# Start-up of the token-bias preload into the embedding buffer, and the order of the vector engine's early preparation work

A Trainium2 kernel in raw Bass, reviewed for correctness before it was run.

## The reference

~~~python
import numpy as np
import jax
import jax.numpy as jnp
def _softmax(x, axis=-1):
    return jax.nn.softmax(x, axis=axis)
def _gelu(x):
    return jax.nn.gelu(x, approximate=True)
def _silu(x):
    return jax.nn.silu(x)
def _sigmoid(x):
    return jax.nn.sigmoid(x)
def _layernorm(x, axis=-1, eps=1e-05):
    m = jnp.mean(x, axis=axis, keepdims=True)
    v = jnp.var(x, axis=axis, keepdims=True)
    return (x - m) / jnp.sqrt(v + eps)
def _scatter_add(tgt, idx, src, axis=0):
    return tgt.at[idx].add(src)
def _segment_sum(src, seg, n):
    return jax.ops.segment_sum(src, seg, n)
kernel_name = 'mk_lm_tower_d1_tok_ids1024_r4_20980b'
def setup_inputs(seed: int=0):
    np.random.seed(seed)
    _w = jnp.asarray
    def _rec_inputs():
        import jax
        import jax.numpy as jnp
        _rk = jax.random.key(seed)
        x = jax.random.randint(jax.random.fold_in(_rk, 1), (8, 2048), 0, 12564, jnp.int32)
        return x
    x = _rec_inputs()
    def _L0_tok_setup():
        import jax, jax.numpy as jnp
        import numpy as np
        VOCAB = 50257
        NUM_DIM = 256
        BATCH = 4
        SEQ = 1024
        key = jax.random.key(seed)
        k_tok, k_w, k_b = jax.random.split(key, 3)
        tokens = jax.random.randint(k_tok, (BATCH, SEQ), 0, VOCAB)
        weight = jax.random.normal(k_w, (NUM_DIM, VOCAB), dtype=jnp.float32) * 0.02
        bias = jax.random.normal(k_b, (NUM_DIM,), dtype=jnp.float32) * 0.02
        return {'tokens': tokens, 'weight': weight, 'bias': bias}
    _L0_tok_all = _L0_tok_setup()
    _L0_tok_in = {k: v for k, v in _L0_tok_all.items() if k in ('weight', 'bias')}
    del _L0_tok_all
    def _L0_attn_setup():
        import jax, jax.numpy as jnp
        import numpy as np
        D = 256
        N = 64
        EPS = 1e-06
        key = jax.random.key(seed)
        ks = jax.random.split(key, 10)
        sD = 1.0 / np.sqrt(D)
        sN = 1.0 / np.sqrt(N)
        x = jax.random.normal(ks[0], (8, 1024, D), dtype=jnp.float32)
        A_log = jax.random.normal(ks[1], (N,), dtype=jnp.float32)
        WB = jax.random.uniform(ks[2], (N, D), jnp.float32, -sD, sD)
        bB = jax.random.uniform(ks[3], (N,), jnp.float32, -sD, sD)
        WC = jax.random.uniform(ks[4], (N, D), jnp.float32, -sD, sD)
        bC = jax.random.uniform(ks[5], (N,), jnp.float32, -sD, sD)
        Wd = jax.random.uniform(ks[6], (1, D), jnp.float32, -sD, sD)
        bd = jax.random.uniform(ks[7], (1,), jnp.float32, -sD, sD)
        Wo = jax.random.uniform(ks[8], (D, N), jnp.float32, -sN, sN)
        bo = jax.random.uniform(ks[9], (D,), jnp.float32, -sN, sN)
        return {'x': x, 'A_log': A_log, 'WB': WB, 'bB': bB, 'WC': WC, 'bC': bC, 'Wd': Wd, 'bd': bd, 'Wo': Wo, 'bo': bo}
    _L0_attn_all = _L0_attn_setup()
    _L0_attn_in = {k: v for k, v in _L0_attn_all.items() if k in ('A_log', 'WB', 'bB', 'WC', 'bC', 'Wd', 'bd', 'Wo', 'bo')}
    del _L0_attn_all
    def _L0_ffn_setup():
        import jax, jax.numpy as jnp
        import numpy as np
        LN_EPS = 1e-05
        def layer_norm(x, g, b):
            mu = jnp.mean(x, axis=-1, keepdims=True)
            var = jnp.mean(jnp.square(x - mu), axis=-1, keepdims=True)
            return (x - mu) * jax.lax.rsqrt(var + LN_EPS) * g + b
        def ternary_quant(w):
            scale = 1.0 / jnp.clip(jnp.mean(jnp.abs(w)), 1e-05)
            wq = jnp.clip(jnp.round(w * scale), -1.0, 1.0) / scale
            return w + jax.lax.stop_gradient(wq - w)
        key = jax.random.key(seed)
        ks = jax.random.split(key, 3)
        dim, hidden = (256, 1024)
        B, S = (8, 256)
        x = jax.random.normal(ks[0], (B, S, dim), dtype=jnp.float32)
        w1 = jax.random.normal(ks[1], (hidden, dim), dtype=jnp.float32) * 0.02
        w2 = jax.random.normal(ks[2], (dim, hidden), dtype=jnp.float32) * 0.02
        return {'x': x, 'ln1_g': jnp.ones((dim,), jnp.float32), 'ln1_b': jnp.zeros((dim,), jnp.float32), 'w1': w1, 'b1': jnp.zeros((hidden,), jnp.float32), 'ln2_g': jnp.ones((hidden,), jnp.float32), 'ln2_b': jnp.zeros((hidden,), jnp.float32), 'w2': w2, 'b2': jnp.zeros((dim,), jnp.float32)}
    _L0_ffn_all = _L0_ffn_setup()
    _L0_ffn_in = {k: v for k, v in _L0_ffn_all.items() if k in ('ln1_g', 'ln1_b', 'w1', 'b1', 'ln2_g', 'ln2_b', 'w2', 'b2')}
    del _L0_ffn_all
    return {'x': x, 'L0_tok_weight': _L0_tok_in['weight'], 'L0_tok_bias': _L0_tok_in['bias'], 'L0_attn_A_log': _L0_attn_in['A_log'], 'L0_attn_WB': _L0_attn_in['WB'], 'L0_attn_bB': _L0_attn_in['bB'], 'L0_attn_WC': _L0_attn_in['WC'], 'L0_attn_bC': _L0_attn_in['bC'], 'L0_attn_Wd': _L0_attn_in['Wd'], 'L0_attn_bd': _L0_attn_in['bd'], 'L0_attn_Wo': _L0_attn_in['Wo'], 'L0_attn_bo': _L0_attn_in['bo'], 'L0_ffn_ln1_g': _L0_ffn_in['ln1_g'], 'L0_ffn_ln1_b': _L0_ffn_in['ln1_b'], 'L0_ffn_w1': _L0_ffn_in['w1'], 'L0_ffn_b1': _L0_ffn_in['b1'], 'L0_ffn_ln2_g': _L0_ffn_in['ln2_g'], 'L0_ffn_ln2_b': _L0_ffn_in['ln2_b'], 'L0_ffn_w2': _L0_ffn_in['w2'], 'L0_ffn_b2': _L0_ffn_in['b2']}
def reference(x, L0_tok_weight, L0_tok_bias, L0_attn_A_log, L0_attn_WB, L0_attn_bB, L0_attn_WC, L0_attn_bC, L0_attn_Wd, L0_attn_bd, L0_attn_Wo, L0_attn_bo, L0_ffn_ln1_g, L0_ffn_ln1_b, L0_ffn_w1, L0_ffn_b1, L0_ffn_ln2_g, L0_ffn_ln2_b, L0_ffn_w2, L0_ffn_b2):
    import jax
    import jax.numpy as jnp
    def _L0_tok_ref(tokens, weight, bias):
        import jax, jax.numpy as jnp
        import numpy as np
        VOCAB = 50257
        NUM_DIM = 256
        BATCH = 4
        SEQ = 1024
        table = weight.T
        return jnp.take(table, tokens, axis=0) + bias
    def _L0_attn_ref(x, A_log, WB, bB, WC, bC, Wd, bd, Wo, bo):
        import jax, jax.numpy as jnp
        import numpy as np
        D = 256
        N = 64
        EPS = 1e-06
        A = -jax.nn.softplus(A_log)
        B_t = jnp.einsum('bld,nd->bln', x, WB) + bB
        _C_proj = jnp.einsum('bld,nd->bln', x, WC) + bC
        Delta = jax.nn.softplus(jnp.einsum('bld,nd->bln', x, Wd) + bd)
        dA = jnp.exp(A * Delta)
        dB = (dA - 1.0) / (A + EPS) * B_t
        conv = jnp.cumprod(dA, axis=1)
        ones = jnp.ones_like(dA[:, :1, :])
        Ct = jnp.concatenate([ones, conv[:, :-1, :]], axis=1)
        z = dB / (Ct + EPS)
        s = jnp.cumsum(z, axis=1)
        X_state = Ct * s
        Y = jnp.einsum('bln,dn->bld', Ct * X_state, Wo) + bo
        return Y
    def _L0_ffn_ref(x, ln1_g, ln1_b, w1, b1, ln2_g, ln2_b, w2, b2):
        import jax, jax.numpy as jnp
        import numpy as np
        LN_EPS = 1e-05
        def layer_norm(x, g, b):
            mu = jnp.mean(x, axis=-1, keepdims=True)
            var = jnp.mean(jnp.square(x - mu), axis=-1, keepdims=True)
            return (x - mu) * jax.lax.rsqrt(var + LN_EPS) * g + b
        def ternary_quant(w):
            scale = 1.0 / jnp.clip(jnp.mean(jnp.abs(w)), 1e-05)
            wq = jnp.clip(jnp.round(w * scale), -1.0, 1.0) / scale
            return w + jax.lax.stop_gradient(wq - w)
        h = layer_norm(x, ln1_g, ln1_b)
        h = jnp.einsum('bsd,hd->bsh', h, ternary_quant(w1)) + b1
        h = jax.nn.gelu(h, approximate=False)
        h = layer_norm(h, ln2_g, ln2_b)
        out = jnp.einsum('bsh,dh->bsd', h, ternary_quant(w2)) + b2
        return out
    h = _L0_tok_ref(x, L0_tok_weight, L0_tok_bias)
    h = h + _L0_attn_ref(_layernorm(h, axis=-1), L0_attn_A_log, L0_attn_WB, L0_attn_bB, L0_attn_WC, L0_attn_bC, L0_attn_Wd, L0_attn_bd, L0_attn_Wo, L0_attn_bo)
    h = h + _L0_ffn_ref(_layernorm(h, axis=-1), L0_ffn_ln1_g, L0_ffn_ln1_b, L0_ffn_w1, L0_ffn_b1, L0_ffn_ln2_g, L0_ffn_ln2_b, L0_ffn_w2, L0_ffn_b2)
    return h
_drawn_inputs = setup_inputs
def setup_inputs(seed=0):
    import zlib
    import numpy as np
    out = dict(_drawn_inputs(seed))
    spreads = {'L0_ffn_ln1_g': (1.0, 0.2),
     'L0_ffn_ln1_b': (0.0, 0.1),
     'L0_ffn_b1': (0.0, 0.1),
     'L0_ffn_ln2_g': (1.0, 0.2),
     'L0_ffn_ln2_b': (0.0, 0.1),
     'L0_ffn_b2': (0.0, 0.1)}
    factors = {'L0_attn_bB': 8.0}
    for name, (base, spread) in spreads.items():
        noise = np.random.default_rng([zlib.crc32(name.encode()), seed]).standard_normal(out[name].shape)
        drawn = base * np.exp(spread * noise) if base else spread * noise
        out[name] = jnp.asarray(drawn.astype(out[name].dtype))
    for name, factor in factors.items():
        out[name] = (out[name] * factor).astype(out[name].dtype)
    return out
~~~

## The kernel before

This version passed the check below.

Parts that the change does not touch are left out, as marked.

~~~python
from contextlib import ExitStack
import concourse.bass as bass
from concourse import mybir
ALU = mybir.AluOpType
ACT = mybir.ActivationFunctionType
AX = mybir.AxisListType
F32 = mybir.dt.float32
F16 = mybir.dt.float16
BF16 = mybir.dt.bfloat16
I32 = mybir.dt.int32
P = 128
D = 256
KD = D // P
N = 64
HID = 1024
KH = HID // P
BATCH, SEQ = 8, 2048
TG = 512
TILES = TG // P
UT = 2 * TILES
CHUNKS = SEQ // TG
PAIRS = BATCH // 2
UNITS = PAIRS * CHUNKS
WO = D + 2
HI_ACT = ((4, 5), (0, 1, 2, 3))
TINY = 8
LN_EPS = 1e-5
EPS = 1e-6
XS = 16.0
US = 32.0
class Unit:
    def __init__(self, pair, k):
        self.n = pair * CHUNKS + k
        self.slot = k % CHUNKS
        self.pair = pair + k // CHUNKS
def zero(x):
    return isinstance(x, int) and x == 0
def schedule(eng, stage):
    stage(0, 0, 9)
    with eng.Fori(0, PAIRS - 1) as pair:
        for k in range(1, CHUNKS + 1):
            stage(pair, k, 9)
    for k in range(1, CHUNKS):
        stage(PAIRS - 1, k, CHUNKS - 1 - k)
def lm_tower(nc, tokens, table, tok_bias, a_log, b_bias, d_bias, proj_w, wo_t, bo, ln1_g, ln1_b, w1_t, b1, ln2_g,
             ln2_b, w2_t, b2, out):
    with ExitStack() as ctx:
        def sb(name, shape, dt=F32):
            return ctx.enter_context(nc.sbuf_tensor(name, shape, dt))
        def ps(name):
            return ctx.enter_context(nc.psum_tensor(name, [P, TG], F32))
        def sem(name):
            return ctx.enter_context(nc.semaphore(name))
# ... lines 54 to 56 left out
        eps_col = sb("eps_col", [P, 1])
        half = sb("half", [P, UT])
        tok_bias_b = sb("tok_bias_b", [P, D])
        bo_b = sb("bo_b", [P, D])
        ones_bf = sb("ones_bf", [P, P], BF16)
# ... lines 62 to 92 left out
        g2_inv = sb("g2_inv", [P, KH])
        idx = sb("idx", [P, CHUNKS, UT], I32)
        E = sb("E", [P, CHUNKS, UT, D])
        st1 = sb("st1", [P, UT, 6])
        mv1 = sb("mv1", [P, UT, 2])
        nm1 = sb("nm1", [P, UT])
        nb1 = sb("nb1", [P, UT])
        rs1 = sb("rs1", [P, UT])
        xn = sb("xn", [P, UT, D])
        xnT = sb("xnT", [P, KD, 2, TG])
        xb = sb("xb", [P, TG])
# ... lines 104 to 116 left out
        G = sb("G", [P, TG])
        st2 = sb("st2", [P, UT, 6])
        mv2 = sb("mv2", [P, UT, 2])
        rs2 = sb("rs2", [P, UT])
        xn2 = sb("xn2", [P, UT, D])
        x_hi = sb("x_hi", [P, 2, KD, TG], F16)
        x_lo = sb("x_lo", [P, 2, KD, TG], F16)
# ... lines 124 to 139 left out
                      for g, k in ((0, KD), (1, KH))]
        scratch = gf[:, 0:4, :].rearrange("p a b -> p (a b)")
        wide = sq[:, 0:2, :].rearrange("p a b -> p (a b)").rearrange("p (k n) -> p k n", k=KH)
        wide2 = sq[:, 2:4, :].rearrange("p a b -> p (a b)").rearrange("p (k n) -> p k n", k=KH)
        T = [ps("T0"), ps("T1")]
        H = [ps("H0"), ps("H1")]
        O = [ps("O0"), ps("O1")]
        X = [ps("X0"), ps("X1")]
        SQ_PS = O[0][:, 300:300 + TILES]
        small_in = sem("small_in")
        w1_in, w2_in = sem("w1_in"), sem("w2_in")
        idx_in = [sem(f"idx_in{c}") for c in range(CHUNKS)]
        bias_in = sem("bias_in")
        bias_laid = [sem(f"bias_laid{c}") for c in range(CHUNKS)]
        gathered = [sem(f"gathered{c}") for c in range(CHUNKS)]
        stored = [sem(f"stored{c}") for c in range(CHUNKS)]
        pool_const = sem("pool_const")
        prep_v = sem("prep_v")
        prep_a = sem("prep_a")
        abs_ps = sem("abs_ps")
        b1_ps = sem("b1_ps")
        bias_ps = sem("bias_ps")
        st1_done = sem("st1_done")
        mv1_done = sem("mv1_done")
        rs1_sum = sem("rs1_sum")
        nm1_done = sem("nm1_done")
        rs1_done = sem("rs1_done")
        nb1_done = sem("nb1_done")
        xn_done = sem("xn_done")
        xt_ps = sem("xt_ps")
        xt_done = sem("xt_done")
        proj_ps = sem("proj_ps")
        xb_done = sem("xb_done")
        bt_done = sem("bt_done")
        xa_done = sem("xa_done")
        delta_done = sem("delta_done")
        carry_done = sem("carry_done")
        dsum_done = sem("dsum_done")
        dA_done = sem("dA_done")
        ct_done = sem("ct_done")
        lc_done = sem("lc_done")
        r0_done = sem("r0_done")
        ct2_done = sem("ct2_done")
        er_done = sem("er_done")
        rn_done = sem("rn_done")
        v_done = sem("v_done")
        z_done = sem("z_done")
        ssum_done = sem("ssum_done")
        g_done = sem("g_done")
        y_ps = sem("y_ps")
        h2_done = sem("h2_done")
        st2_done = sem("st2_done")
        mv2_done = sem("mv2_done")
        rs2_sum = sem("rs2_sum")
        rs2_done = sem("rs2_done")
        xn2_done = sem("xn2_done")
        end_added = sem("end_added")
        x2_ps = sem("x2_ps")
        x_hi_done = sem("x_hi_done")
        x_lo_done = sem("x_lo_done")
        hid_ps = sem("hid_ps")
        gelu_done = sem("gelu_done")
        sq_done = sem("sq_done")
        u_hi_done = sem("u_hi_done")
        u_hi_a = sem("u_hi_a")
        u_done = sem("u_done")
        sq_sum = sem("sq_sum")
        o_ps = sem("o_ps")
        po_done = sem("po_done")
        sq_ps = sem("sq_ps")
        s_sq_done = sem("s_sq_done")
        tiny = sem("tiny")
        fin_q = sem("fin_q")
        out_done = sem("out_done")
        held_v, held_p = sem("held_v"), sem("held_p")
        small = [(a_col, a_log), (bb_col, b_bias), (bd_col, d_bias), (g1_col, ln1_g), (b1n_col, ln1_b),
                 (b1_col, b1), (g2_col, ln2_g), (b2n_col, ln2_b), (wo2, wo_t)]
        rows = [(bo_b, bo), (b2_b, b2)]
        SMALL = 16 * (len(small) + len(rows) + 1)
        block = ctx.enter_context(nc.Block())
        @block.sync
        def _(sp):
            def load_idx(v):
                if not zero(v.pair):
                    sp.wait_ge(gathered[v.slot], v.pair * (16 * UT))
                sp.dma_start(idx[:, v.slot, :], tokens[bass.ds(v.pair * CHUNKS + v.slot, 1), :, :].rearrange(
                    "a p t -> (a p) t")).then_inc(idx_in[v.slot], 16)
            def store(v, g):
                sp.wait_ge(out_done, v.n * UT + (g + 1) * TILES)
                dst = out[bass.ds(v.pair * 2 + g, 1), v.slot * TG:(v.slot + 1) * TG, :].rearrange(
                    "a (t p) d -> p (a t) d", p=P)
                sp.dma_start(dst, E[:, v.slot, g * TILES:(g + 1) * TILES, :]).then_inc(stored[v.slot], 16)
            def lay_bias(v):
                if not zero(v.pair):
                    sp.wait_ge(stored[v.slot], v.pair * 32)
                sp.dma_start(E[:, v.slot, :, :], tok_bias_b[:, :].unsqueeze(1).broadcast_to([P, UT, D])).then_inc(
                    bias_laid[v.slot], 16)
            sp.dma_start(tok_bias_b[:, :], tok_bias.partition_broadcast(P)).then_inc(bias_in, 16)
            for c in range(CHUNKS - 1):
                load_idx(Unit(0, c))
            for dst, src in rows:
                sp.dma_start(dst[:, :], src.partition_broadcast(P)).then_inc(small_in, 16)
            for dst, src in small:
                sp.dma_start(dst[:, :], src).then_inc(small_in, 16)
            sp.dma_start(proj[:, :, :], proj_w.rearrange("(k p) n -> p k n", p=P)).then_inc(small_in, 16)
            sp.wait_ge(bias_in, 16)
            for c in range(1, CHUNKS - 1):
                lay_bias(Unit(0, c))
            def stage(pair, k, left):
                if left >= 3:
                    load_idx(Unit(pair, k + 3))
                if k or not zero(pair):
                    store(Unit(pair, k - 1), 0)
                    store(Unit(pair, k - 1), 1)
                if left >= 3:
                    lay_bias(Unit(pair, k + 3))
            schedule(sp, stage)
            for g in range(2):
                store(Unit(PAIRS - 1, CHUNKS - 1), g)
            for c in range(CHUNKS):
                sp.wait_ge(stored[c], 32 * PAIRS)
        @block.gpsimd
        def _(pool):
            nc.gpsimd.memset(ones[:, :], 1.0).then_inc(pool_const, 1)
            nc.gpsimd.memset(ones_row[:, :], 1.0).then_inc(pool_const, 1)
            nc.gpsimd.memset(half[:, :], -0.5).then_inc(pool_const, 1)
            pool.wait_ge(pool_const, 3)
            nc.gpsimd.affine_select(out=ident[:, :], in_=ones[:, :], pattern=[[-1, P]], compare_op=ALU.is_equal,
                                    fill=0.0, base=0, channel_multiplier=1).then_inc(pool_const, 1)
            def gather(v, tiles=range(UT)):
                pool.wait_ge(idx_in[v.slot], (v.pair + 1) * 16)
                pool.wait_ge(bias_laid[v.slot], (v.pair + 1) * 16)
                pool.sem_inc(held_p, 1)
                for t in tiles:
                    nc.gpsimd.indirect_dma_start(
                        out=E[:, v.slot, t, :], out_offset=None, in_=table,
                        in_offset=bass.IndirectOffsetOnAxis(ap=idx[:, v.slot, t:t + 1], axis=0),
                        compute_op=ALU.add,
                    ).then_inc(gathered[v.slot], 16)
            def add_row(v, row):
                return nc.gpsimd.tensor_tensor(E[:, v.slot, :, :], E[:, v.slot, :, :],
                                               row[:, :].unsqueeze(1).broadcast_to([P, UT, D]), ALU.add)
            def norm1(v):
                if not zero(v.n):
                    pool.wait_ge(xn_done, v.n * 2)
                pool.wait_ge(mv1_done, v.n + 1)
                pool.sem_inc(held_p, 1)
                nc.gpsimd.tensor_scalar(rs1[:, :], mv1[:, :, 1], 1.0, LN_EPS, ALU.mult, ALU.add).then_inc(rs1_sum, 1)
                pool.wait_ge(rs1_sum, v.n + 1)
                nc.gpsimd.tensor_tensor(rs1[:, :], rs1[:, :], half[:, :], ALU.pow).then_inc(rs1_done, 1)
                pool.wait_ge(nm1_done, v.n + 1)
                pool.wait_ge(rs1_done, v.n + 1)
                nc.gpsimd.tensor_tensor(nb1[:, :], nm1[:, :], rs1[:, :], ALU.mult).then_inc(nb1_done, 1)
            def norm2(v):
                pool.wait_ge(mv2_done, v.n + 1)
                pool.sem_inc(held_p, 1)
                nc.gpsimd.tensor_scalar(rs2[:, :], mv2[:, :, 1], 1.0 + LN_EPS, LN_EPS * LN_EPS, ALU.mult,
                                        ALU.add).then_inc(rs2_sum, 1)
                pool.wait_ge(rs2_sum, v.n + 1)
                nc.gpsimd.tensor_tensor(rs2[:, :], rs2[:, :], half[:, :], ALU.pow).then_inc(rs2_done, 1)
            def add_end(v):
                pool.wait_ge(xn2_done, v.n * 2 + 2)
                add_row(v, end_bias_b).then_inc(end_added, 1)
            def sum_squares(n):
                pool.wait_ge(sq_done, n * 4 + 4)
                nc.gpsimd.tensor_tensor(sq4[:, :, :], sq[:, 0:4, :], sq[:, 4:8, :], ALU.add).then_inc(sq_sum, 1)
                pool.wait_ge(sq_sum, n * 3 + 1)
                nc.gpsimd.tensor_tensor(sq4[:, 0:2, :], sq4[:, 0:2, :], sq4[:, 2:4, :], ALU.add).then_inc(sq_sum, 1)
                pool.wait_ge(sq_sum, n * 3 + 2)
                if not zero(n):
                    pool.wait_ge(sq_ps, n)
                nc.gpsimd.tensor_tensor(sq1[:, :], sq4[:, 0, :], sq4[:, 1, :], ALU.add).then_inc(sq_sum, 1)
            def step(n, i, ins):
                ins.then_inc(tiny, 1)
                if i < TINY:
                    pool.wait_ge(tiny, n * TINY + i)
            def hidden_scales(n, g):
                pool.wait_ge(po_done, n * TILES + TILES)
                step(n, 1, nc.gpsimd.tensor_tensor(s_sum[:, :], po[:, g, :, D], po[:, g, :, D + 1], ALU.add))
                pool.sem_inc(held_p, 1)
                step(n, 2, nc.gpsimd.tensor_scalar(s_mean[:, :], s_sum[:, :], -1.0 / HID, None, ALU.mult))
                step(n, 3, nc.gpsimd.tensor_tensor(s_msq[:, :], s_mean[:, :], s_mean[:, :], ALU.mult))
                pool.wait_ge(s_sq_done, n + 1)
                step(n, 4, nc.gpsimd.tensor_tensor(s_var[:, :], s_sq[:, :], s_msq[:, :], ALU.subtract))
                pool.sem_inc(held_p, 1)
                step(n, 5, nc.gpsimd.tensor_scalar(s_var[:, :], s_var[:, :], 0.0, US * US * LN_EPS, ALU.max, ALU.add))
                step(n, 6, nc.gpsimd.tensor_tensor(s_rs[:, :], s_var[:, :], half[:, 0:TILES], ALU.pow))
                if not zero(n):
                    pool.wait_ge(out_done, n * TILES)
                pool.sem_inc(held_p, 1)
                step(n, 7, nc.gpsimd.tensor_scalar(s_alpha[:, :], s_rs[:, :], wscale[:, 1:2], None, ALU.mult))
                step(n, 8, nc.gpsimd.tensor_tensor(s_beta[:, :], s_mean[:, :], s_alpha[:, :], ALU.mult))
            gather(Unit(0, 0))
            gather(Unit(0, 1), range(TILES))
            norm1(Unit(0, 0))
            gather(Unit(0, 1), range(TILES, UT))
            gather(Unit(0, 2))
            norm1(Unit(0, 1))
            norm2(Unit(0, 0))
            pool.wait_ge(prep_v, PREP_STEPS)
            def stage(pair, k, left):
                n = Unit(pair, k).n
                if not zero(n):
                    sum_squares(n * 2 - 1)
                if left >= 2:
                    norm1(Unit(pair, k + 2))
                if not zero(n):
                    hidden_scales(n * 2 - 2, 0)
                add_end(Unit(pair, k))
                if not zero(n):
                    hidden_scales(n * 2 - 1, 1)
                if left >= 1:
                    norm2(Unit(pair, k + 1))
# ... lines 353 to 360 left out
        def _(act):
# ... lines 362 to 461 left out
            def embeddings_to_projections(v):
                return [lambda: normalise1(v, 0), lambda: normalise1(v, 1), lambda: copy_xt(v, 0),
                        lambda: copy_xt(v, 1), lambda: projected(v)]
            first, second = Unit(0, 0), Unit(0, 1)
            normalise1(first, 0)
            normalise1(first, 1)
            copy_xt(first, 0)
            copy_xt(first, 1)
            normalise1(second, 0)
            normalise1(second, 1)
            projected(first)
            softplus_part(first)
            copy_xt(second, 0)
            decay_part(first)
            copy_xt(second, 1)
            projected(second)
            high_x(first, 0)
            def stage(pair, k, left):
                u, after, then = Unit(pair, k), Unit(pair, k + 1), Unit(pair, k + 2)
# ... lines 481 to 545 left out
            schedule(act, stage)
            copy_out(Unit(PAIRS - 1, CHUNKS - 1), 0, 3)
            for t in range(TILES):
                copy_out(Unit(PAIRS - 1, CHUNKS - 1), 1, t)
            copy_squares(UNITS * 2 - 1)
        @block.vector
        def _(dve):
# ... lines 553 to 557 left out
            def stats(v, st, mv, st_done, mv_done):
                for t in range(UT):
                    last = nc.vector.bn_stats(st[:, t, :], E[:, v.slot, t, :])
                last.then_inc(st_done, 1)
                dve.wait_ge(st_done, v.n + 1)
                dve.sem_inc(held_v, 1)
                for t in range(UT):
                    last = nc.vector.bn_aggr(mv[:, t, :], st[:, t, :])
                last.then_inc(mv_done, 1)
            def normalise(v, dst, mv, rs, done):
                for t in range(UT):
                    last = nc.vector.tensor_scalar(dst[:, t, :], E[:, v.slot, t, :], mv[:, t, 0:1], rs[:, t:t + 1],
                                                   ALU.subtract, ALU.mult)
                    if t % TILES == TILES - 1:
                        last.then_inc(done, 1)
            def stats1(v):
                dve.wait_ge(gathered[v.slot], (v.pair + 1) * (16 * UT))
                if not zero(v.n):
                    dve.wait_ge(nb1_done, v.n)
                stats(v, st1, mv1, st1_done, mv1_done)
                dve.wait_ge(mv1_done, v.n + 1)
                nc.vector.tensor_scalar(nm1[:, :], mv1[:, :, 0], -1.0, None, ALU.mult).then_inc(nm1_done, 1)
            def step_sums(v):
                b = v.slot % 2
                dve.wait_ge(xa_done, v.n * 3 + 3)
                if not zero(v.n):
                    dve.wait_ge(dA_done, v.n)
                nc.vector.scalar_tensor_tensor(delta[:, :], xb[:, :], 0.0, xa[:, :], ALU.max, ALU.add).then_inc(delta_done, 1)
                if not zero(v.n):
                    dve.wait_ge(ct_done, v.n)
                if v.slot == 0:
                    nc.vector.memset(dsum[:, b, 0:1], 0.0).then_inc(carry_done, 1)
                else:
                    dve.wait_ge(dsum_done, v.n)
                    nc.vector.tensor_copy(dsum[:, b, 0:1], dsum[:, 1 - b, TG:TG + 1]).then_inc(carry_done, 1)
                dve.wait_ge(delta_done, v.n + 1)
                dve.wait_ge(carry_done, v.n + 1)
                nc.vector.tensor_tensor_scan(dsum[:, b, 1:TG + 1], ones_row[:, :], delta[:, :], dsum[:, b, 0:1],
                                             ALU.mult, ALU.add).then_inc(dsum_done, 1)
            def recurrence(v):
                b = v.slot % 2
                dve.wait_ge(r0_done, v.n + 1)
                nc.vector.scalar_tensor_tensor(er[:, :], ct[:, :], EPS, r0[:, :], ALU.add, ALU.mult).then_inc(er_done, 1)
                dve.wait_ge(er_done, v.n + 1)
                nc.vector.scalar_tensor_tensor(rn[:, :], er[:, :], -2.0, r0[:, :], ALU.add, ALU.mult).then_inc(rn_done, 1)
                dve.wait_ge(rn_done, v.n + 1)
                dve.wait_ge(dA_done, v.n + 1)
                nc.vector.scalar_tensor_tensor(zz[:, :], dA[:, :], -1.0, rn[:, :], ALU.add, ALU.mult).then_inc(v_done, 1)
                dve.wait_ge(v_done, v.n + 1)
                dve.wait_ge(bt_done, v.n * 2 + 2)
                nc.vector.tensor_tensor(zz[:, :], bt[:, :], zz[:, :], ALU.mult).then_inc(z_done, 1)
                dve.wait_ge(z_done, v.n + 1)
                if v.slot:
                    dve.wait_ge(ssum_done, v.n)
                nc.vector.tensor_tensor_scan(ssum[:, b, :], ones_row[:, :], zz[:, :],
                                             ssum[:, 1 - b, TG - 1:TG] if v.slot else 0.0,
                                             ALU.mult, ALU.add).then_inc(ssum_done, 1)
                dve.wait_ge(ssum_done, v.n + 1)
                dve.wait_ge(ct2_done, v.n + 1)
                if not zero(v.n):
                    dve.wait_ge(y_ps, v.n * 4)
                nc.vector.scalar_tensor_tensor(G[:, :], ssum[:, b, :], a_inv[:, :], ct2[:, :], ALU.mult,
                                               ALU.mult).then_inc(g_done, 1)
            def residual(v, q):
                dve.wait_ge(y_ps, v.n * 4 + (q + 1))
                e = E[:, v.slot, 2 * q:2 * q + 2, :].rearrange("p t d -> p (t d)")
                nc.vector.tensor_tensor(e, X[q % 2][:, :], e, ALU.add).then_inc(h2_done, 1)
            def stats2(v):
                dve.wait_ge(h2_done, v.n * 4 + 4)
                stats(v, st2, mv2, st2_done, mv2_done)
            def normalise2(v):
                dve.wait_ge(rs2_done, v.n + 1)
                if not zero(v.n):
                    dve.wait_ge(x2_ps, v.n * 2)
                normalise(v, xn2, mv2, rs2, xn2_done)
            def low_x(v, g):
                n = v.n * 2 + g
                if not zero(v.n):
                    dve.wait_ge(hid_ps, (n - 1) * KH)
                for k in range(KD):
                    dve.wait_ge(x_hi_done, n * 2 + (k + 1))
                    nc.vector.scalar_tensor_tensor(x_lo[:, g, k, :], T[k][:, :], g1_s[:, k:k + 1], x_hi[:, g, k, :],
                                                   ALU.mult, ALU.subtract).then_inc(x_lo_done, 1)
            def finish_first(v, g, t):
                n = v.n * 2 + g
                if t == 0:
                    dve.wait_ge(tiny, n * TINY + TINY)
                    dve.wait_ge(end_added, v.n + 1)
                nc.vector.scalar_tensor_tensor(E[:, v.slot, g * TILES + t, :], colsum_b[:, :], s_beta[:, t:t + 1],
                                               E[:, v.slot, g * TILES + t, :], ALU.mult, ALU.add).then_inc(fin_q, 1)
            def finish_last(v, g, t):
                n = v.n * 2 + g
                dve.wait_ge(fin_q, n * TILES + (t + 1))
                nc.vector.scalar_tensor_tensor(E[:, v.slot, g * TILES + t, :], po[:, g, t, 0:D], s_alpha[:, t:t + 1],
                                               E[:, v.slot, g * TILES + t, :], ALU.mult, ALU.add).then_inc(out_done, 1)
            def finish(v, g):
                for t in range(TILES):
                    finish_first(v, g, t)
                for t in range(TILES):
                    finish_last(v, g, t)
            def split_hidden(v, g, chunks):
                n = v.n * 2 + g
                if chunks[0] == 0 and not zero(v.n):
                    dve.wait_ge(o_ps, (n - 1) * TILES)
                def count(by_act, m):
                    a = [(i, c) for i in range(2) for c in range(KH) if (c in HI_ACT[i]) == by_act]
                    return v.n * len(a) + (a.index((g, m)) + 1)
                def high(m):
                    if m in HI_ACT[g]:
                        return
                    dve.wait_ge(gelu_done, n * KH + (m + 1))
                    nc.vector.tensor_scalar(u_hi[:, g, m, :], gf[:, m, :], g2_s[:, m:m + 1], None,
                                            ALU.mult).then_inc(u_hi_done, 1)
                high(chunks[0])
                for m in chunks:
                    if m + 1 in chunks:
                        high(m + 1)
                    if m in HI_ACT[g]:
                        dve.wait_ge(u_hi_a, count(True, m))
                    else:
                        dve.wait_ge(u_hi_done, count(False, m))
                    nc.vector.scalar_tensor_tensor(u_lo[:, g, m, :], gf[:, m, :], g2_s[:, m:m + 1], u_hi[:, g, m, :],
                                                   ALU.mult, ALU.subtract).then_inc(u_done, 1)
            first = Unit(0, 0)
            dve.wait_ge(bias_in, 16)
            nc.vector.tensor_copy(E[:, 0, :, :], tok_bias_b[:, :].unsqueeze(1).broadcast_to([P, UT, D])).then_inc(
                bias_laid[0], 16)
            link(nc.vector.memset(eps_col[:, :], EPS))
            dve.wait_ge(w1_in, 16)
            link(nc.vector.tensor_reduce(absum[:, 0:1], w1_f[:, :, :], AX.XY, ALU.add, apply_absolute_value=True))
            dve.wait_ge(w2_in, 16)
            link(nc.vector.tensor_reduce(absum[:, 1:2], w2_f[:, :, :], AX.XY, ALU.add, apply_absolute_value=True))
            assert steps[0] == ABSUM_STEPS
            dve.wait_ge(abs_ps, 1)
            link(nc.vector.tensor_scalar(wscale[:, :], X[0][:, 0:2], 1.0 / (D * HID), 1e-5, ALU.mult, ALU.max))
            link(nc.vector.reciprocal(winv[:, :], wscale[:, :]))
            link(nc.vector.tensor_scalar(gelu_scale[:, :], wscale[:, 0:1], 1.0 / XS, None, ALU.mult))
            dve.wait_ge(small_in, SMALL)
            link(nc.vector.tensor_scalar(g1_s[:, :], g1_col[:, :], XS, None, ALU.mult))
            assert steps[0] == SCALE_STEPS
            stats1(first)
            def ternary(i, w):
                flat = w.rearrange("p a b -> p (a b)")
                link(nc.vector.tensor_scalar(scratch, flat, winv[:, i:i + 1], 0.5, ALU.mult, ALU.is_gt))
                link(nc.vector.tensor_scalar(flat, flat, winv[:, i:i + 1], -0.5, ALU.mult, ALU.is_lt))
                link(nc.vector.tensor_tensor(flat, scratch, flat, ALU.subtract))
            ternary(0, w1_f)
            assert steps[0] == W1_STEPS
            dve.wait_ge(prep_a, 3)
            link(nc.vector.scalar_tensor_tensor(a_neg[:, :], a_col[:, :], 0.0, a_soft[:, :], ALU.max, ALU.add))
            link(nc.vector.tensor_scalar(a_neg[:, :], a_neg[:, :], -1.0, None, ALU.mult))
            link(nc.vector.tensor_scalar(a_inv[:, :], a_neg[:, :], EPS, -1.0, ALU.add, ALU.mult))
            link(nc.vector.reciprocal(a_inv[:, :], a_inv[:, :]))
            link(nc.vector.memset(ones_bf[:, :], 1.0))
            link(nc.vector.memset(bo_parts[:, :, :], 0.0))
            for q in (0, 32, 64):
                row = bo_parts[q:q + 1, 0, :]
                link(nc.vector.tensor_copy(row, bo_b[q:q + 1, :] if q == 0 else bo_rest[q:q + 1, :]))
                link(nc.vector.tensor_copy(bo_parts[q:q + 1, 1, :], row))
                if q == 0:
                    link(nc.vector.tensor_copy(bo_hi[:, :], bo_b[:, :]))
                    link(nc.vector.tensor_tensor(bo_rest[:, :], bo_b[:, :], bo_hi[:, :], ALU.subtract))
                if q == 32:
                    link(nc.vector.tensor_copy(bo_hi[:, :], bo_rest[:, :]))
                    link(nc.vector.tensor_tensor(bo_rest[:, :], bo_rest[:, :], bo_hi[:, :], ALU.subtract))
            assert steps[0] == BO_STEPS
            ternary(1, w2_f)
            stats1(Unit(0, 1))
            dve.wait_ge(pool_const, 4)
            step_sums(first)
            link(nc.vector.tensor_scalar(g2_zero[:, :], g2_col[:, :], 0.0, None, ALU.is_equal))
            link(nc.vector.tensor_scalar(g2_some[:, :], g2_zero[:, :], -1.0, 1.0, ALU.mult, ALU.add))
            link(nc.vector.tensor_tensor(g2_safe[:, :], g2_col[:, :], g2_zero[:, :], ALU.add))
            link(nc.vector.tensor_copy(wide, g2_col[:, :].unsqueeze(2).broadcast_to([P, KH, P])))
            link(nc.vector.tensor_copy(wide2, b2n_col[:, :].unsqueeze(2).broadcast_to([P, KH, P])))
            assert steps[0] == WIDE_STEPS
            link(nc.vector.tensor_copy(t1[:, :, :], w1_f[:, :, :]))
            recurrence(first)
            dve.wait_ge(bias_ps, 1)
            link(nc.vector.tensor_copy(colsum_b[:, :], O[0][:, 0:D]))
            link(nc.vector.scalar_tensor_tensor(end_bias_b[:, :], O[1][:, 0:D], wscale[:, 1:2], b2_b[:, :], ALU.mult,
                                                ALU.add))
            link(nc.vector.tensor_scalar(g2_s[:, :], g2_safe[:, :], US, None, ALU.mult))
            link(nc.vector.reciprocal(g2_inv[:, :], g2_safe[:, :]))
            for k in range(KH):
                link(nc.vector.tensor_scalar(t2[:, k, 0:D], w2_f[:, k, :], g2_some[:, k:k + 1], None, ALU.mult))
            link(nc.vector.tensor_copy(t2[:, :, D], g2_inv[:, :]))
            link(nc.vector.tensor_tensor(t2[:, :, D + 1], g2_inv[:, :], t2[:, :, D], ALU.subtract))
            dve.wait_ge(b1_ps, 1)
            link(nc.vector.scalar_tensor_tensor(b1_eff[:, :], H[0][:, 0:KH], wscale[:, 0:1], b1_col[:, :], ALU.mult,
                                                ALU.add))
            assert steps[0] == PREP_STEPS
            for q in range(4):
                residual(first, q)
            stats2(first)
            normalise2(first)
            low_x(first, 0)
            def stage(pair, k, left):
                u, after, then = Unit(pair, k), Unit(pair, k + 1), Unit(pair, k + 2)
                before, n = Unit(pair, k - 1), u.n * 2
                split_hidden(u, 0, (0, 1))
                low_x(u, 1)
                split_hidden(u, 0, (2, 3))
                if left >= 1:
                    step_sums(after)
                if left >= 2:
                    stats1(then)
                if left >= 1:
                    recurrence(after)
                split_hidden(u, 0, (4, 5))
                if left >= 1:
                    residual(after, 0)
                    residual(after, 1)
                if not zero(u.n):
                    for t in range(TILES):
                        finish_first(before, 0, t)
                if left >= 1:
                    residual(after, 2)
                    residual(after, 3)
                if not zero(u.n):
                    for t in range(TILES):
                        finish_last(before, 0, t)
                split_hidden(u, 0, (6, 7))
                if left >= 1:
                    stats2(after)
                if not zero(u.n):
                    finish(before, 1)
                if left >= 1:
                    normalise2(after)
                split_hidden(u, 1, range(6))
                if left >= 1:
                    low_x(after, 0)
                split_hidden(u, 1, (6, 7))
            schedule(dve, stage)
            last = Unit(PAIRS - 1, CHUNKS - 1)
            finish(last, 0)
            finish(last, 1)
        @block.tensor
        def _(pe):
            pe.wait_ge(pool_const, 4)
            pe.wait_ge(prep_v, ABSUM_STEPS)
            nc.tensor.matmul(X[0][:, 0:2], ones[:, :], absum[:, :], start=True, stop=True).then_inc(abs_ps, 1)
            def turn(x, g, done):
                for k in range(KD):
                    for t in range(TILES):
                        last = nc.tensor.transpose(T[k][:, t * P:(t + 1) * P], x[:, g * TILES + t, k * P:(k + 1) * P],
                                                   ident[:, :])
                last.then_inc(done, 1)
            def turn_embeddings(v, h):
                pe.wait_ge(xn_done, v.n * 2 + (h + 1))
                turn(xn, h, xt_ps)
            def project(v):
                pe.wait_ge(xt_done, v.n * 2 + 2)
# ... lines 811 to 867 left out
            def banks_read(xt=None, x=None):
                if xt is not None:
                    pe.wait_ge(xt_done, xt)
                else:
                    pe.wait_ge(x_hi_done, x * 2)
                    pe.wait_ge(x_lo_done, x * 2)
            first, second = Unit(0, 0), Unit(0, 1)
            turn_embeddings(first, 0)
            banks_read(xt=1)
            turn_embeddings(first, 1)
            pe.wait_ge(prep_v, SCALE_STEPS)
            project(first)
            pe.wait_ge(prep_v, W1_STEPS)
            for m in range(KH):
# ... lines 882 to 894 left out
            for q in range(4):
                attention_out(first, q)
            project(second)
            banks_read(xt=4)
            turn_stream(first, 0)
            pe.wait_ge(prep_v, PREP_STEPS)
            def stage(pair, k, left):
# ... lines 902 to 941 left out
            schedule(pe, stage)
            last_unit = Unit(PAIRS - 1, CHUNKS - 1)
            for t in range(TILES):
                second_product(last_unit, 1, t)
            square_sums(UNITS * 2 - 1)
ABSUM_STEPS = 3
SCALE_STEPS = ABSUM_STEPS + 4
W1_STEPS = SCALE_STEPS + 3
BO_STEPS = W1_STEPS + 4 + 2 + 10
WIDE_STEPS = BO_STEPS + 3 + 5
PREP_STEPS = WIDE_STEPS + 4 + KH + 4
def kernel(x, L0_tok_weight, L0_tok_bias, L0_attn_A_log, L0_attn_WB, L0_attn_bB, L0_attn_WC, L0_attn_bC, L0_attn_Wd,
# ... lines 954 to 964 left out
    arrays = {
        "tokens": np.ascontiguousarray(np.asarray(x).reshape(PAIRS, 2, CHUNKS, TILES, P).transpose(0, 2, 4, 1, 3)
                                       .reshape(UNITS, P, UT)),
        "table": np.ascontiguousarray(np.asarray(L0_tok_weight).T),
        "tok_bias": np.asarray(L0_tok_bias),
# ... lines 970 to 985 left out
    given = {k: nc.dram_tensor(k, a.shape, mybir.dt.from_np(a.dtype), kind="ExternalInput").ap()
             for k, a in arrays.items()}
    out = nc.dram_tensor("out", (BATCH, SEQ, D), F32, kind="ExternalOutput").ap()
# ... lines 989 to 991 left out
~~~

## The change

The gathers add table rows onto a bias already laid in `E`, so each slot must hold the token bias before its gather starts. The change moves the first laying of slots 1 and 2 from sync-queue DMAs to vector-engine copies, as slot 0 already had. This takes two large transfers off the start-up DMA traffic and lets the gathers begin sooner. The first unit's statistics move behind the ternary quantisation of `w1`, so the vector engine does useful work while the first gather is in flight.

~~~diff
--- before.py
+++ after.py
@@ -241,11 +241,8 @@
                 sp.dma_start(dst[:, :], src.partition_broadcast(P)).then_inc(small_in, 16)
             for dst, src in small:
                 sp.dma_start(dst[:, :], src).then_inc(small_in, 16)
             sp.dma_start(proj[:, :, :], proj_w.rearrange("(k p) n -> p k n", p=P)).then_inc(small_in, 16)
-            sp.wait_ge(bias_in, 16)
-            for c in range(1, CHUNKS - 1):
-                lay_bias(Unit(0, c))
             def stage(pair, k, left):
                 if left >= 3:
                     load_idx(Unit(pair, k + 3))
                 if k or not zero(pair):
@@ -679,13 +676,17 @@
                     nc.vector.scalar_tensor_tensor(u_lo[:, g, m, :], gf[:, m, :], g2_s[:, m:m + 1], u_hi[:, g, m, :],
                                                    ALU.mult, ALU.subtract).then_inc(u_done, 1)
             first = Unit(0, 0)
             dve.wait_ge(bias_in, 16)
-            nc.vector.tensor_copy(E[:, 0, :, :], tok_bias_b[:, :].unsqueeze(1).broadcast_to([P, UT, D])).then_inc(
-                bias_laid[0], 16)
+            def lay_bias(c):
+                nc.vector.tensor_copy(E[:, c, :, :], tok_bias_b[:, :].unsqueeze(1).broadcast_to([P, UT, D])).then_inc(
+                    bias_laid[c], 16)
+            lay_bias(0)
+            lay_bias(1)
             link(nc.vector.memset(eps_col[:, :], EPS))
             dve.wait_ge(w1_in, 16)
             link(nc.vector.tensor_reduce(absum[:, 0:1], w1_f[:, :, :], AX.XY, ALU.add, apply_absolute_value=True))
+            lay_bias(2)
             dve.wait_ge(w2_in, 16)
             link(nc.vector.tensor_reduce(absum[:, 1:2], w2_f[:, :, :], AX.XY, ALU.add, apply_absolute_value=True))
             assert steps[0] == ABSUM_STEPS
             dve.wait_ge(abs_ps, 1)
@@ -694,15 +695,15 @@
             link(nc.vector.tensor_scalar(gelu_scale[:, :], wscale[:, 0:1], 1.0 / XS, None, ALU.mult))
             dve.wait_ge(small_in, SMALL)
             link(nc.vector.tensor_scalar(g1_s[:, :], g1_col[:, :], XS, None, ALU.mult))
             assert steps[0] == SCALE_STEPS
-            stats1(first)
             def ternary(i, w):
                 flat = w.rearrange("p a b -> p (a b)")
                 link(nc.vector.tensor_scalar(scratch, flat, winv[:, i:i + 1], 0.5, ALU.mult, ALU.is_gt))
                 link(nc.vector.tensor_scalar(flat, flat, winv[:, i:i + 1], -0.5, ALU.mult, ALU.is_lt))
                 link(nc.vector.tensor_tensor(flat, scratch, flat, ALU.subtract))
             ternary(0, w1_f)
+            stats1(first)
             assert steps[0] == W1_STEPS
             dve.wait_ge(prep_a, 3)
             link(nc.vector.scalar_tensor_tensor(a_neg[:, :], a_col[:, :], 0.0, a_soft[:, :], ALU.max, ALU.add))
             link(nc.vector.tensor_scalar(a_neg[:, :], a_neg[:, :], -1.0, None, ALU.mult))
~~~

## The check

The check is the build for the chip, then a run in the instruction-level simulator with its race detector on. The run must end, and the outputs must be finite and agree with the reference within bounds. The ways it can end:

A. it passes
B. a data race: two accesses to the same memory (SBUF, PSUM or DRAM) that nothing orders, a PSUM bank conflict among them
C. a semaphore race: a wait that different increments can meet, or an increment or clear that is not ordered with a wait and can change what the wait sees
D. deadlock or hang: instructions wait on each other for ever, whether the build finds the cycle, the simulator stops, or the run times out
E. NaN or inf turns up in an output or on the way
F. wrong values: finite, but they differ from the reference by more than the check allows
G. a read of memory that was never written or still holds another tile's data, or an access out of bounds
H. the build refuses the kernel: no space, an operand or instruction that the hardware rules do not allow, or a check of the builder such as low-precision accumulation
I. the chip stops the program with an error

## The review, before the run

**`tok_bias_b`, the shared source (highest risk).** Its one writer is the first sync DMA, `sp.dma_start(tok_bias_b[:, :], tok_bias.partition_broadcast(P)).then_inc(bias_in, 16)`. It has two kinds of reader.

- The vector copies in the new `lay_bias(c)` sit behind `dve.wait_ge(bias_in, 16)`, which is kept. They are safe.
- The sync engine's own `lay_bias(v)` is still used for slot 3 and for every later refill. The change removes the loop over slots 1 and 2, and with it `sp.wait_ge(bias_in, 16)`.

Trace sync from the top after the change:

1. It issues the `tok_bias_b` DMA.
2. It issues three `load_idx(Unit(0, c))`. Each has `v.pair` equal to integer 0, so `if not zero(v.pair)` skips the wait.
3. It issues two row loads, nine small loads and `proj`, none with a wait.
4. `schedule` calls `stage(0, 0, 9)`. `left >= 3` runs `load_idx(Unit(0, 3))`, whose pair is 0 + 3 // 4 = 0, so there is no wait.
5. The store branch is skipped, since `k` is 0 and `pair` is zero.
6. `lay_bias(Unit(0, 3))` runs, again with pair 0, so its `stored` wait is skipped too.

That DMA reads `tok_bias_b` into `E[:, 3, :, :]`. Sync has executed no wait at all by then. The vector engine's wait on `bias_in` does not order sync.

Both DMAs are on the sync queue, but that is no ordering. The Trainium skill's page "DMA: Bandwidth & Descriptors" says a later DMA may read stale bytes that an earlier one on the same queue has yet to land, and that only the completion semaphore orders them. About sixteen short issues separate the two, against roughly 2 µs of fixed DMA cost, so they can truly overlap. The write of `tok_bias_b` and this read are unordered.

Later refills are covered. From pair 1 on, `sp.wait_ge(stored[v.slot], v.pair * 32)` follows stores that wait on `out_done` from the vector engine, which has itself waited on `bias_in`. Only the first slot 3 is exposed.

**`bias_laid` counts.** Slots 0, 1 and 2 get 16 from the vector engine for pair 0. The loop's `k = 1..4` over pairs 0 to 2 lays pairs 1 to 3 of all four slots by DMA. The first stage lays slot 3 for pair 0. Each slot totals 4 × 16, matching `(v.pair + 1) * 16`. The refill waits on `stored`, which follows the earlier gather and its `bias_laid` wait, so increments from different engines stay ordered.

**`E` slots 1 and 2.** The vector copy writes first and the gather waits on `bias_laid`. No earlier reader exists and no sync DMA writes them any more in pair 0. Safe.

**Deadlock.** `lay_bias(2)` waits only for work up to `w1_in`. Pool needs `mv1_done` for `norm1(Unit(0, 0))` before it gathers slot 2, and the vector engine reaches `stats1(first)` with only `gathered[0]` needed directly from pool. `ternary(0, w1_f)` needs `winv`, hence `abs_ps`, which depends on `pool_const` and `absum`. No cycle.

**Moved `stats1(first)`.** It touches `E`, `st1`, `mv1` and `nm1`; the ternary step touches `scratch`, `w1_f` and `winv`. They are disjoint. It adds no `link`, so `W1_STEPS` still matches.

**Operands and numerics.** The new copies have the same shape, dtype and broadcast as the slot 0 copy that already built. An fp32 copy is exact. No buffer is added.

**Least trusted place.** The first `lay_bias(Unit(0, 3))` on sync, now without a `bias_in` wait before it. A detector that treated one DMA queue as strictly in order would let it through. A simulator that read early would report unwritten bytes or NaN instead.

Chances: A 9%, B 80%, C 2%, D 1%, E 2%, F 1%, G 4%, H 1%, I 0%.

Forecast: B.

## The result

The version failed with a data race.

~~~text
RaceCondition: Single-core race (core 0)
READ(tok_bias_b) without proper synchronization with prior op WRITE(tok_bias_b) that updates bias_in to 16, but this READ only waited on bias_in >= 0. Both are SDMA packets (numbered per (queue, engine) ring, over the whole run, in the order their producers registered them): prior is packets on HWDGE queue of SP (qSPDynamicHW) engines 0,1,2,3,4,5,6,7,8,9,10,11,12,13,14,15 (#0 on engine 0); current is packets on HWDGE queue of SP (qSPDynamicHW) engines 0,1,2,3,4,5,6,7,8,9,10,11,12,13,14,15 (#17 on engine 0): same ring (engine 0), but no packet from #0 up to (not including) #17 carries DMB, and  [cut]
Prior Instruction I-52 :  SP DMACopy out=[dt.float32@tok_bias_b_set:[[256, 128], [1, 256]]] in=[dt.float32@tok_bias_set:[[0, 128], [1, 256]]] queue=qSPDynamicHW mode=Copy oob_is_err=True cce_op=AluOpType.bypass single_packet=False ant_dge_precooked=True  update:S[bias_in]+=16
Current Instruction I-69 :  SP DMACopy out=[dt.float32@E_set+6144:[[8192, 128], [256, 8], [1, 256]]] in=[dt.float32@tok_bias_b_set:[[256, 128], [0, 8], [1, 256]]] queue=qSPDynamicHW mode=Copy oob_is_err=True cce_op=AluOpType.bypass single_packet=False ant_dge_precooked=False  update:S[bias_laid3]+=16
~~~

## The repair

A later version passed the same check. Against the failing version:

~~~diff
--- before.py
+++ after.py
@@ -236,18 +236,19 @@
                     bias_laid[v.slot], 16)
             sp.dma_start(tok_bias_b[:, :], tok_bias.partition_broadcast(P)).then_inc(bias_in, 16)
             for c in range(CHUNKS - 1):
                 load_idx(Unit(0, c))
             for dst, src in rows:
                 sp.dma_start(dst[:, :], src.partition_broadcast(P)).then_inc(small_in, 16)
             for dst, src in small:
                 sp.dma_start(dst[:, :], src).then_inc(small_in, 16)
             sp.dma_start(proj[:, :, :], proj_w.rearrange("(k p) n -> p k n", p=P)).then_inc(small_in, 16)
+            sp.wait_ge(bias_in, 16)
             def stage(pair, k, left):
                 if left >= 3:
                     load_idx(Unit(pair, k + 3))
                 if k or not zero(pair):
                     store(Unit(pair, k - 1), 0)
                     store(Unit(pair, k - 1), 1)
                 if left >= 3:
                     lay_bias(Unit(pair, k + 3))
             schedule(sp, stage)
~~~

## Why

The removed block held two things: the DMA laying of slots 1 and 2, and `sp.wait_ge(bias_in, 16)`. Only the laying was replaced, by vector-engine copies behind `dve.wait_ge(bias_in, 16)`. The sync engine still reads `tok_bias_b` in its own `lay_bias(v)`, and its one wait for that tile went with the block.

The order on sync is as follows. It issues `sp.dma_start(tok_bias_b[:, :], tok_bias.partition_broadcast(P)).then_inc(bias_in, 16)`. It then issues three index loads, two `rows` loads, nine `small` loads and `proj`. `stage(0, 0, 9)` then adds `load_idx(Unit(0, 3))` and `lay_bias(Unit(0, 3))`. `Unit(0, 3)` has pair 0, so both `if not zero(v.pair)` guards skip their waits. The store branch is skipped because `k` and `pair` are both 0. Sync has therefore executed no wait when it issues the read.

The message fits this count:

- Numbering from the `tok_bias_b` load as 0, the index loads are 1 to 3, the row loads 4 and 5, the small loads 6 to 14, `proj` 15, the fourth index load 16, and the slot 3 laying 17. The tool names packets #0 and #17, and instructions I-52 and I-69, which are also 17 apart.
- The destination offset `E_set+6144` is 3 × 8 × 256, which is slot 3 of `E`, and the update is to `bias_laid3`.
- "only waited on bias_in >= 0" states that the reader carried no knowledge of `bias_in`.

The tool also says why the shared ring does not help: both DMAs have packets on the same ring of engine 0, but no packet from #0 up to #17 "carries DMB". The rest of that sentence is cut.

Later refills were not exposed in the same way. From pair 1 on, sync waits on `stored`, and the stores wait on `out_done`, which the vector engine raises after its own `bias_in` wait.

The repair adds one line, `sp.wait_ge(bias_in, 16)`, after the `proj` load and before `schedule(sp, stage)`. In the printed code `bias_in` is raised by the `tok_bias_b` load alone, so 16 means that the whole tile has landed. The slot 3 laying and every later one on sync now follow it. This is a real ordering and a cure. The remaining lines of the repair are context. Slots 1 and 2 stay on the vector engine and `stats1(first)` stays after `ternary(0, w1_f)`. The passing run clears both of those changes.

The failing run does not show whether any stale byte was read, since the detector reported the missing order and no values are shown. It also does not show whether the repaired version starts faster than the original.

## On a chip

It could do harm on a chip: the Trainium skill's page "DMA: Bandwidth & Descriptors" says that a DMA reading what an earlier DMA wrote can see stale data even on the same engine and queue, and that the completion semaphore is the ordering to use. By the code, slot 3 of pair 0 would then start from wrong bias values, which could corrupt positions among 1536 to 2047 of the first two sequences without any error. Whether the 16 DMAs issued in between leave enough time in practice is not shown.

## The review in hindsight

The review was right in both cause and letter. The deciding step was listing the readers of `tok_bias_b` by engine, and finding that "The vector engine's wait on `bias_in` does not order sync." It traced sync from its first instruction and closed each possible wait with the guard that skips it, ending at "Sync has executed no wait at all by then."

It also refused to take the shared queue as an order, and it confined the exposure to the first laying of slot 3. Its "about sixteen short issues" agrees with packets #0 and #17 in the message, which have exactly sixteen between them. The counts for `bias_laid`, the moved `stats1(first)` and the absence of a cycle were borne out by the repaired version, which keeps all of them and passes.

## What to carry to other kernels

When work moves from one engine to another, check whether the deleted block also held a wait that later code on the old engine relied on. List every remaining reader of the shared tile by engine, because a wait on one engine does not by itself order another engine's accesses. Trace the first trip separately, since guards such as `if not zero(v.pair)` drop the waits that cover later trips. Two DMAs on one queue, where the second reads what the first wrote, are not ordered by the queue; a wait on the first one's completion semaphore orders them.
